# A change to a kernel

A Trainium2 kernel in raw Bass. Each change is traced through the code before it is run; then its result is given, and at the end why.

## The inputs

From the reference program:

~~~python
kernel_name = 'mk_prb_d1_jaxref_r4_78d7f6'
_drawn_inputs = setup_inputs
def setup_inputs(seed: int=0):
    np.random.seed(seed)
    _w = jnp.asarray
    def _L0_attn_setup():
        import jax, jax.numpy as jnp
        import numpy as np
        D_MODEL = 256
        D_STATE = 16
        D_CONV = 4
        EXPAND = 2
        D_INNER = D_MODEL * EXPAND
        B_SZ = 2
        SEQ = 1024
        key = jax.random.key(seed)
        ks = jax.random.split(key, 11)
        rn = lambda i, shape, scale=1.0: jax.random.normal(ks[i], shape, jnp.float32) * scale
        return {'x': rn(0, (B_SZ, SEQ, D_MODEL)), 'W_in': rn(1, (D_MODEL, D_INNER), D_MODEL ** (-0.5)), 'b_in': rn(2, (D_INNER,), 0.01), 'conv_w': rn(3, (D_INNER, 1, D_CONV), 0.1), 'conv_b': rn(4, (D_INNER,), 0.01), 'A': rn(5, (D_STATE, D_STATE), 0.1), 'Bp': rn(6, (D_STATE,)), 'Cp': rn(7, (D_STATE,)), 'Dp': rn(8, (1,)), 'W_out': rn(9, (D_INNER, D_MODEL), D_INNER ** (-0.5)), 'b_out': rn(10, (D_MODEL,), 0.01)}
    _L0_attn_in = _L0_attn_setup()
    def _L0_ffn_setup():
        import jax, jax.numpy as jnp
        import numpy as np
        NUM_HEADS = 16
        TOP_K = 2
        key = jax.random.key(seed)
        ks = jax.random.split(key, 5)
        B, S, D, E = (4, 512, 256, 8)
        scale = 0.02
        return {'x': jax.random.normal(ks[0], (B, S, D), dtype=jnp.float32), 'W_qkv': jax.random.normal(ks[1], (D, 3 * D), dtype=jnp.float32) * scale, 'b_qkv': jnp.zeros((3 * D,), dtype=jnp.float32), 'W_gate': jax.random.normal(ks[2], (D, E), dtype=jnp.float32) * scale, 'b_gate': jnp.zeros((E,), dtype=jnp.float32), 'W_experts': jax.random.normal(ks[3], (E, D, D), dtype=jnp.float32) * scale, 'b_experts': jnp.zeros((E, D), dtype=jnp.float32)}
    _L0_ffn_in = _L0_ffn_setup()
    _d = {'L0_attn_x': _L0_attn_in['x'], 'L0_attn_W_in': _L0_attn_in['W_in'], 'L0_attn_b_in': _L0_attn_in['b_in'], 'L0_attn_conv_w': _L0_attn_in['conv_w'], 'L0_attn_conv_b': _L0_attn_in['conv_b'], 'L0_attn_A': _L0_attn_in['A'], 'L0_attn_Bp': _L0_attn_in['Bp'], 'L0_attn_Cp': _L0_attn_in['Cp'], 'L0_attn_Dp': _L0_attn_in['Dp'], 'L0_attn_W_out': _L0_attn_in['W_out'], 'L0_attn_b_out': _L0_attn_in['b_out'], 'L0_ffn_W_qkv': _L0_ffn_in['W_qkv'], 'L0_ffn_b_qkv': _L0_ffn_in['b_qkv'], 'L0_ffn_W_gate': _L0_ffn_in['W_gate'], 'L0_ffn_b_gate': _L0_ffn_in['b_gate'], 'L0_ffn_W_experts': _L0_ffn_in['W_experts'], 'L0_ffn_b_experts': _L0_ffn_in['b_experts']}
    _x0 = _d['L0_attn_x']
    _d['L0_attn_x'] = jax.random.normal(jax.random.fold_in(jax.random.key(seed), 1), (8, 512, 256), dtype=_x0.dtype)
    del _x0
    return _d
def setup_inputs(seed=0):
    import zlib
    import numpy as np
    out = dict(_drawn_inputs(seed))
    spreads = {'L0_ffn_b_qkv': (0.0, 0.1),
     'L0_ffn_b_gate': (0.0, 0.273),
     'L0_ffn_b_experts': (0.0, 0.361)}
    factors = {'L0_attn_b_in': 8.0, 'L0_attn_b_out': 6.082, 'L0_ffn_W_qkv': 4.433}
    for name, (base, spread) in spreads.items():
        noise = np.random.default_rng([zlib.crc32(name.encode()), seed]).standard_normal(out[name].shape)
        drawn = base * np.exp(spread * noise) if base else spread * noise
        out[name] = jnp.asarray(drawn.astype(out[name].dtype))
    for name, factor in factors.items():
        out[name] = (out[name] * factor).astype(out[name].dtype)
    return out
~~~

## The kernel

This version passes the check below. Parts that the changes do not touch are left out, as marked.

~~~python
from contextlib import ExitStack
import concourse.bass as bass
from concourse import mybir
F32 = mybir.dt.float32
F32R = mybir.dt.float32r
ALU = mybir.AluOpType
ACT = mybir.ActivationFunctionType
AX = mybir.AxisListType
NB = 8
S = 512
D = 256
NG = 4 * NB
# ... lines 13 to 20 stand in the diff
    def name(self, key, sem, value):
        assert key not in self.at, key
        self.at[key] = (sem, value)
class Queue:
    def __init__(self, marks, sem):
        self.marks, self.sem, self.count, self.ops = marks, sem, 0, []
    def do(self, fn, needs=(), tell=None):
        if tell is not None:
            self.count += 1
            self.marks.name(tell, self.sem, self.count)
        self.ops.append((fn, list(needs), self.sem if tell is not None else None, 1))
    def dma(self, fn, needs, tell, sem, counts):
        counts[sem.name] = counts.get(sem.name, 0) + 16
        self.marks.name(tell, sem, counts[sem.name])
        self.ops.append((fn, list(needs), sem, 16))
    def emit(self, eng):
        seen = {}
        for fn, needs, sem, inc in self.ops:
            most = {}
            for key in needs:
                s, v = self.marks.at[key]
# ... lines 42 to 47 left out
            ins = fn(eng)
            if sem is not None:
                ins.then_inc(sem, inc)
def program(nc, x, wqk, bqk, wvg, bv, bg, win, bin_, cw, cb, A, AT, Bp, Cp, Dp, wout, bout, wexp, bexp, out, kd, rd):
    ctx = ExitStack()
    with ctx:
        def sb(name, shape, dt=F32):
            return ctx.enter_context(nc.sbuf_tensor(name, shape, dt))
# ... lines 56 to 62 stand in the diff
        qkh = sb("qkh", [128, 2, 512], F32R)
        qkl = sb("qkl", [128, 2, 512], F32R)
        wqkh = sb("wqkh", [128, 2, 512], F32R)
        wqkl = sb("wqkl", [128, 2, 512], F32R)
        wvh = sb("wvh", [128, 2, 264], F32R)
        wvl = sb("wvl", [128, 2, 264], F32R)
        winh = sb("winh", [128, 2, 512], F32R)
        winl = sb("winl", [128, 2, 512], F32R)
# ... lines 71 to 76 left out
        Bt = sb("Bt", [128, 4, 512])
        V = sb("V", [128, 2, 4, 16, 17])
        acc = sb("acc", [128, 3, 4, 256])
        xTh = sb("xTh", [128, 2, 512], F32R)
        xTl = sb("xTl", [128, 2, 512], F32R)
        xn = sb("xn", [128, 4, 256])
        xh = sb("xh", [128, 1024], F32R)
        xl = sb("xl", [128, 1024], F32R)
        yh = sb("yh", [128, 2, 512], F32R)
        yl = sb("yl", [128, 2, 512], F32R)
        ys = sb("ys", [128, 2, 512])
# ... lines 88 to 94 stand in the diff
        cpad = sb("cpad", [128, 4, 8])
        cT = sb("cT", [8, 512])
        wr = sb("wr", [128, 8])
        mx = sb("mx", [128, 2, 16])
        mh = sb("mh", [16, 128], F32R)
        ml = sb("ml", [16, 128], F32R)
        st6 = sb("st6", [128, 4, 6])
        mv = sb("mv", [128, 4, 2])
        rs = sb("rs", [128, 4])
        ve = sb("ve", [128, 4])
# ... lines 105 to 110 stand in the diff
        cbc = sb("cbc", [128, 4])
        bw = sb("bw", [128, 4, 4])
        G = sb("G", [128, 10, 4, 8])
        g4 = sb("g4", [128, 6, 4])
        am = sb("am", [16, 2, 16])
        Pm = sb("Pm", [16, 2, 32])
        cpc = sb("cpc", [16, 1])
        V0 = th[0:16, :]
        kp = ys[0:1, :, :].rearrange("p a c -> p (a c)")[:, 0:768]
        dpc = sb("dpc", [1, 1])
        xhn = xh[:, :].rearrange("p (a c) -> p a c", a=4)
        xln = xl[:, :].rearrange("p (a c) -> p a c", a=4)
        zh = xh[:, :].rearrange("p (a c) -> p a c", a=2)
        zl = xl[:, :].rearrange("p (a c) -> p a c", a=2)
        Rraw = ys[:, :, :].rearrange("p a c -> p (a c)")[:, 0:640]
        onesf = ot[:, 0:128]
        marks = Marks()
        counts = {}
        PE, DV, AC, PO, SP = (Queue(marks, sem(f"s_{n}")) for n in ("pe", "dve", "act", "pool", "sp"))
# ... lines 130 to 136 left out
        def F(ap):
            return ap.bitcast(F32)
        def dma(q, dst, src, needs, tell, s):
            q.dma(lambda e: e.dma_start(dst, src), needs, tell, s, counts)
        def load_x(b, q=SP):
            dma(q, acc[:, b % 3, :, :], x[b].rearrange("(a p) d -> p a d", p=128),
                [("store", b - 3)] if b >= 3 else [[], [("wl", "we2")], [("wl", "out")]][b], ("x", b), s_x[b % 3])
        def kp_rows(w):
            return w.rearrange("(k p) n -> p k n", p=128)
        stages = [
            ("qk", Pt[:, 0:2, :], wqk, wqkh, wqkl, 1.0),
            ("vg", Pt[:, 2:4, :].rearrange("p a c -> p (a c)")[:, 0:528].rearrange("p (k n) -> p k n", k=2),
# ... lines 149 to 155 stand in the diff
            ("we3", xn[:, :, :].rearrange("p a c -> p (a c)").rearrange("p (k n) -> p k n", k=2),
             wexp[:, 1536:2048], weh[:, :, 1536:2048], wel[:, :, 1536:2048], 1.0),
        ]
        load_x(0)
# ... lines 160 to 166 stand in the diff
        for n, (dst, src) in enumerate(small[:5]):
            dma(PO, dst, src, [], ("c", names[n]), s_c[n])
        for n, (key, stg, src, hi, lo, sc) in enumerate(stages[:7]):
            dma(SP if n % 2 == 0 else AC, stg, kp_rows(src), [], ("w", key), s_w[n])
            if n == 1:
                for i in (5, 6, 7):
                    dma(SP, small[i][0], small[i][1], [], ("c", names[i]), s_c[i])
        for i in range(8, 12):
            dma(SP, small[i][0], small[i][1], [], ("c", names[i]), s_c[i])
        dma(SP, be[:, :], bexp, [], ("c", "be"), s_c[12])
        PO.do(lambda e: e.memset(mhalf[:, :], -0.5), [], ("mhalf",))
        PO.do(lambda e: e.memset(ident[:, :], 0.0), [], ("id0",))
        PO.do(lambda e: e.affine_select(out=ident[:, :], in_=ident[:, :], compare_op=ALU.not_equal, fill=1.0,
                                        base=0, pattern=[[-1, 128]], channel_multiplier=1),
              [("id0",)], ("ident",))
        for k in range(8):
            PO.do(lambda e, k=k: e.memset(wr[:, k:k + 1], float(8 - k)), [], ("wr",) if k == 7 else None)
        PO.do(lambda e: e.memset(kp, 0.0), [], ("kp0",))
        PO.do(lambda e: e.memset(onesf, 1.0), [], ("ones",))
        PO.do(lambda e: e.memset(F(qst[64:96, :, :, :]), 0.0), [("ones",)], ("qpad",))
# ... lines 187 to 194 stand in the diff
                  [("w", key)], ("wh", key))
            h = hi[:, :, :] if key[0:2] != "we" else hi
            lw = lo[:, :, :] if key[0:2] != "we" else lo
            if sc != 1.0:
                for a in range(4):
                    eng.do(lambda e, a=a: e.scalar_tensor_tensor(out=lw[:, a, :], in0=stg[:, a, :], scalar=sc,
                                                                 in1=F(h)[:, a, :], op0=ALU.mult,
                                                                 op1=ALU.subtract),
# ... lines 203 to 208 stand in the diff
            DV.do(lambda e: e.bn_aggr(mv[:, a, :], st6[:, a, :]),
                  [("bn", b, a)] + ([("xn", b - 1, a)] if b else []), ("ag", b, a))
            if a == 3:
                DV.do(lambda e: e.tensor_scalar(ve[:, :], mv[:, :, 1], 1e-5, None, ALU.add),
                      [("ag", b, i) for i in range(4)], ("ve", b))
                PO.do(lambda e: e.tensor_tensor(rs[:, :], ve[:, :], mhalf[:, :], ALU.pow),
                      [("ve", b), ("mhalf",)], ("rs", b))
        def ln_norm(b, a):
            xa = acc[:, b % 3, a, :]
            DV.do(lambda e: e.tensor_scalar(xn[:, a, :], xa, mv[:, a, 0:1], rs[:, a:a + 1],
                                            ALU.subtract, ALU.mult),
                  [("rs", b)] + ([("xl", b - 1, a), ("T", b - 1, 1)] if b else []), ("xn", b, a))
            free = [("Y", b - 1, 3)] if b else []
# ... lines 222 to 232 stand in the diff
        def three(P, pairs, tell, needs, start=True, stop=True):
            n = 3 * len(pairs)
            k = 0
            for (lh, ll), (rh, rl) in pairs:
                for u, v in ((lh, rh), (ll, rh), (lh, rl)):
                    PE.do(lambda e, u=u, v=v, k=k: e.matmul(P, u, v, start=(start and k == 0),
                                                            stop=(stop and k == n - 1)),
                          needs if k == 0 else [], tell if k == n - 1 else None)
                    k += 1
        def unit_T(b, f):
            i, P, needs = bank()
            for a in range(4):
                PE.do(lambda e, a=a: e.transpose(P[:, 128 * a:128 * a + 128], xn[:, a, 128 * f:128 * f + 128],
# ... lines 246 to 254 stand in the diff
        def unit_V(b, a):
            i, P, needs = bank()
# ... lines 257 to 280 stand in the diff
            src, val = 3, "g"
            wrb = wr[:, :].unsqueeze(1).to_broadcast([128, 4, 8])
            for r in range(2):
                step(f"x{r}", lambda e, src=src: e.tensor_reduce(g4[:, 3, :], G[:, src, :, :], AX.X, ALU.max),
                     [val] if r == 0 else [val, "q0"])
# ... lines 286 to 292 stand in the diff
                                                             ALU.is_equal), [f"y{r}"])
                if r == 0:
                    step("d", lambda e: e.scalar_tensor_tensor(out=G[:, 8, :, :], in0=G[:, 6, :, :], scalar=-2.0,
                                                               in1=G[:, 3, :, :], op0=ALU.mult, op1=ALU.add),
# ... lines 297 to 311 stand in the diff
            i, P, needs = bank()
            m = 2 * w + half
            cs = slice(128 * m, 128 * m + 128)
            three(P[:, :], [((wqkh[:, f, cs], wqkl[:, f, cs]), (xTh[:, f, :], xTl[:, f, :])) for f in range(2)],
# ... lines 316 to 326 stand in the diff
            fs = slice(128 * f, 128 * f + 128)
            k = 0
            for c, (lo, n, r) in enumerate(((0, 512, 128), (128, 384, 128), (256, 256, 128), (256, 256, 0))):
                for u, v in ((xhn, Rh), (xln, Rh), (xhn, Rl)):
                    PE.do(lambda e, c=c, lo=lo, n=n, r=r, u=u, v=v, k=k: e.matmul(
                        P[:, lo:lo + n], u[:, c, fs], v[:, r:r + n], start=(k == 0), stop=(k == 11)),
                        needs + [("xh", b, 3), ("xl", b, 3), ("Rh",), ("Rl",)] if k == 0 else [],
# ... lines 334 to 347 stand in the diff
            three(P[:, :], [((winh[:, f, ds], winl[:, f, ds]), (zh[:, f, :], zl[:, f, :])) for f in range(2)],
                  ("Y", b, d), needs + [("zh", b, 0), ("zh", b, 1), ("zl", b, 0), ("zl", b, 1),
# ... lines 350 to 369 stand in the diff
            if half == 1:
# ... lines 371 to 378 stand in the diff
            DV.do(lambda e: e.tensor_scalar(bw[:, d, :], cwc[:, d, :], binc[:, d:d + 1], None, ALU.mult),
                  [("c", "cw"), ("c", "bin")], ("bw", d))
            DV.do(lambda e: e.tensor_scalar(Bt[:, d, :], sr, cbc[:, d:d + 1], None, ALU.mult),
                  [("sr",), ("c", "cb"), ("wl", "we0"), ("wl", "we1")], ("B", d, -1))
            for s in range(4):
                DV.do(lambda e, s=s: e.scalar_tensor_tensor(out=Bt[:, d, s:512], in0=sr[:, 0:512 - s],
                                                            scalar=bw[:, d, 3 - s:4 - s], in1=Bt[:, d, s:512],
                                                            op0=ALU.mult, op1=ALU.add),
                      [("bw", d), ("B", d, s - 1)], ("B", d, s) if s < 3 else ("B", d))
        def unit_O(b, half, a2):
            i, P, needs = bank()
            ready = [("yh", 4 * b + 2 * half + k) for k in range(2)] + [("yl", 4 * b + 2 * half + k) for k in range(2)]
            ready += [("wh", "out"), ("wl", "out")]
            for a in (2 * a2, 2 * a2 + 1):
                o = P[:, 256 * (a % 2):256 * (a % 2) + 256]
                ts = slice(128 * a, 128 * a + 128)
                if half == 0:
                    PE.do(lambda e, a=a, o=o: e.matmul(o, cT[:, 128 * a:128 * a + 128], be[:, :],
                                                       start=True, stop=False),
                          needs + [("cT", b), ("c", "be")])
                three(o, [((yh[:, k, ts], yl[:, k, ts]), (wouth[:, 2 * half + k, :], woutl[:, 2 * half + k, :]))
# ... lines 400 to 408 stand in the diff
            return [last.get((b, a), ("ax", b, a))]
        def unit_M(b, n):
            i, P, needs = bank()
            a, e2 = n // 4, n % 4
            ts = slice(128 * a, 128 * a + 128)
            es = slice(512 * e2, 512 * e2 + 512)
# ... lines 415 to 428 stand in the diff
        def krylov(s):
            i, P, needs = bank()
            m = 1 << s
            pw = Pm[:, s % 2, 0:16]
            pt = Pm[:, s % 2, 16:32]
            need = needs + [("pm", s), ("kv", s - 1) if s else ("c", "Bp")]
            PE.do(lambda e: e.matmul(P[0:16, 0:m], pt, V0[:, 0:m], start=True, stop=True), need,
                  ("kx", s) if s == 8 else None)
            if s < 8:
                PE.do(lambda e: e.matmul(P[0:16, 256:272], pt, pw, start=True, stop=True))
                PE.do(lambda e: e.matmul(P[0:16, 272:288], pw, pt, start=True, stop=True), [], ("kx", s))
                DV.do(lambda e: e.tensor_copy(Pm[:, (s + 1) % 2, :], P[0:16, 256:288]), [("kx", s)],
                      ("pm", s + 1))
            DV.do(lambda e: e.tensor_copy(V0[:, m:2 * m], P[0:16, 0:m]), [("kx", s)], ("kv", s))
            fill["read"][i] = [("kv", s)] + ([("pm", s + 1)] if s < 8 else [])
        def response():
# ... lines 445 to 447 left out
            DV.do(lambda e: e.tensor_copy(kp[:, 256:768], P[0:1, :]), [("kr",), ("kp0",)], ("kp1",))
            DV.do(lambda e: e.tensor_tensor(kp[:, 256:257], kp[:, 256:257], dpc[:, :], ALU.add),
                  [("kp1",), ("c", "Dp")], ("kp",))
            fill["read"][i] = [("kp1",)]
            dma(SP, kd[:, 0:768], kp, [("kp",)], ("kd",), s_k)
            dma(SP, bass.AP(rd.tensor, 0, [[897, 128], [1, 767]]), bass.AP(kd.tensor, 1, [[0, 128], [1, 767]]),
                [("kd",)], ("rd",), s_k)
            dma(SP, Rraw, rd[:, 127:767], [("rd",)], ("Rraw",), s_k)
            AC.do(lambda e: e.copy(Rh[:, :], Rraw), [("Rraw",)], ("Rh",))
            DV.do(lambda e: e.tensor_tensor(Rl[:, :], Rraw, F(Rh[:, :]), ALU.subtract), [("Rh",)], ("Rl",))
        SR = th[:, :]
        def steps():
# ... lines 460 to 464 left out
            DV.do(lambda e: e.tensor_copy(SR, P[:, :]), [("ss",), ("Rl",)], ("sr",))
            fill["read"][i] = [("sr",)]
            marks.at[("s_ready",)] = marks.at[("sr",)]
        def stack(g):
            r, p = g % 3, 64 * (g % 2)
            b, half = g // 4, (g % 4) // 2
            need = [("qkh", b, half, 0), ("qkh", b, half, 1), ("qkl", b, half, 0), ("qkl", b, half, 1)]
            if g >= 3:
                need += [("ST", 16 * (g - 3) + 15)]
            parts = [(qst, 0, qkh, 0), (qst, 1, qkh, 0), (qst, 2, qkl, 0), (qst, 3, qkl, 0),
                     (kst, 0, qkh, 1), (kst, 1, qkl, 1), (kst, 2, qkh, 1), (kst, 3, qkl, 1)]
            for k, (dst, row, src, w) in enumerate(parts):
                dma(SP, F(dst[16 * row:16 * row + 16, r, :, :]), F(src[p:p + 64, w, :]), need, ("st", g, k), s_st[r])
        def scores(n):
            g, j, a = n // 16, n % 16 // 4, n % 4
            r = g % 3
            P = SB[n % 2]
            need = [("mx", n - 2)] if n >= 2 else []
            if n % 16 == 0:
                need += [("st", g, k) for k in range(8)] + [("qpad",), ("kpad",)]
            PE.do(lambda e: e.matmul(P[:, :], qst[0:96, r, j, 128 * a:128 * a + 128], kst[0:96, r, j, :],
                                     start=True, stop=True), need, ("S", n))
            DV.do(lambda e: e.tensor_reduce(mx[:, g % 2, n % 16:n % 16 + 1], P[:, :], AX.X, ALU.max),
                  [("S", n)] + ([("mt", g - 2)] if g >= 2 and n % 16 == 0 else []), ("mx", n))
        def maxima(g):
            i, P, needs = bank()
# ... lines 491 to 497 stand in the diff
            for k, m in enumerate((mh, ml)):
                dma(SP, F(qst[96 + k:97 + k, g % 3, :, :]), F(m[:, :]), [("ml", g)]
                    + ([("ST", 16 * (g - 3) + 15)] if g >= 3 else []), ("mr", g, k), s_m[g % 3])
        def turned(n):
            g, a, j = n // 16, n % 16 // 4, n % 4
            r = g % 3
            P = TB[n % 2]
            need = [("ex", n - 2)] if n >= 2 else []
            if n % 16 == 0:
                need += [("mr", g, 0), ("mr", g, 1), ("kneg",)]
# ... lines 508 to 526 stand in the diff
            i, P, needs = bank()
            for a in range(4):
                PE.do(lambda e, a=a: e.transpose(P[:, 128 * a:128 * a + 128], ot[:, 128 * a:128 * a + 128],
# ... lines 530 to 551 stand in the diff
        common = [(10, unit_QK, 1, 0), (14, unit_QK, 1, 1), (18, unit_M, 7), (19, unit_M, 8), (21, unit_M, 9),
                  (22, unit_M, 10), (24, unit_M, 11), (25, unit_M, 12), (27, unit_M, 13), (28, unit_M, 14),
                  (30, unit_M, 15)]
        usual = [(-32, unit_T, 0), (-31, unit_T, 1), (-29, unit_Z, 0), (-28, unit_Z, 1), (-25, unit_V, 0),
                 (-24, unit_V, 1), (-23, unit_V, 2), (-22, unit_V, 3), (-21, unit_QK, 0, 0), (-19, unit_QK, 0, 1),
                 (-17, unit_Y, 0), (-15, unit_C), (-14, unit_Y, 1), (-12, unit_M, 0), (-10, unit_M, 1),
# ... lines 558 to 576 stand in the diff
            put(-39, 1, ln_norm, 0, a)
        put(-39, 2, split, 0, DV)
        put(-39, 2, split, 1, DV)
        def we3():
            key, stg, src, hi, lo, sc = stages[7]
            dma(SP, stg, kp_rows(src), [("T", 0, 1), ("xl", 0, 3)], ("w", key), s_w[7])
        put(-30, 9, we3)
# ... lines 584 to 594 stand in the diff
            put(16 * g + 15 + PV_LAG + 1, 3, outputs_a, g)
            put(16 * g + 15 + PV_LAG + 2, 4, outputs_b, g)
        for n in range(NI):
# ... lines 598 to 605 stand in the diff
        @block.tensor
        def _(e):
            PE.emit(e)
        @block.vector
        def _(e):
            DV.emit(e)
        @block.scalar
        def _(e):
            AC.emit(e)
        @block.gpsimd
        def _(e):
            PO.emit(e)
        @block.sync
        def _(e):
            SP.emit(e)
def kernel(**inputs):
# ... lines 622 to 630 left out
    lay = {
        "x": t["L0_attn_x"],
        "wqk": heads(wqkv[:, 0:512]),
        "bqk": heads(bqkv[0:512]).reshape(4, 128).T,
        "wvg": _np.concatenate([wqkv[:, 512:768], t["L0_ffn_W_gate"]], axis=1),
        "bv": _np.broadcast_to(bqkv[512:768], (128, 256)),
# ... lines 637 to 652 left out
    arrays, args = {}, []
    for name, a in lay.items():
        a = _np.ascontiguousarray(a)
        arrays[f"in_{name}"] = a
        args.append(nc.dram_tensor(f"in_{name}", a.shape, _mybir.dt.from_np(a.dtype), kind="ExternalInput").ap())
# ... lines 658 to 663 left out
~~~

## The check

Each version is built for the chip and then run in the instruction-level simulator with its race detector on. The run must end, and the outputs must be finite and agree with the reference within bounds. A version can fail by a data race, a semaphore race, a deadlock, NaN or inf, wrong values, a read of memory that it has not written, or a refusal by the build. The simulator fills memory that was never written with NaN and refuses most reads of bytes that still belong to an earlier tile.

## Change 1, to the kernel above

~~~diff
--- before.py
+++ after.py
@@ -13,8 +13,8 @@
 NI = 16 * NG
 ST_LAG = 21
 PV_LAG = ST_LAG + 3
-NP = 6
-NE = 8
+NP = 5
+GSTEP = 3
 class Marks:
     def __init__(self):
         self.at = {}
@@ -56,7 +56,7 @@
         def sem(name):
             return ctx.enter_context(nc.semaphore(name))
         PS = [ctx.enter_context(nc.psum_tensor(f"PS{i}", [128, 512], F32)) for i in range(8)]
-        SB, TB, OB, FB = PS[0:2], PS[2:4], PS[4:6], PS[6:8]
+        SB, TB, OB, FB = PS[0:2], PS[2:4], PS[4], PS[5:8]
         qst = sb("qst", [98, 3, 4, 512], F32R)
         kst = sb("kst", [98, 3, 4, 512], F32R)
         Pt = sb("Pt", [128, NP, 512])
@@ -88,7 +88,6 @@
         th = sb("th", [128, 512])
         ot = sb("ot", [128, 512])
         ident = sb("ident", [128, 128])
-        bvb = sb("bvb", [128, 256])
         boutb = sb("boutb", [128, 256])
         bgb = sb("bgb", [128, 8])
         be = sb("be", [8, 256])
@@ -105,6 +104,8 @@
         mhalf = sb("mhalf", [128, 4])
         rc = sb("rc", [128, 16])
         at = sb("at", [128, 256])
+        mt = sb("mt", [128, 2, 2, 256])
+        bvb = at[:, :]
         bq = sb("bq", [128, 4])
         binc = sb("binc", [128, 4])
         cwc = sb("cwc", [128, 4, 4])
@@ -149,7 +150,7 @@
              wvg, wvh, wvl, 1.0),
             ("we0", Bt[:, 0:2, :], wexp[:, 0:512], weh[:, :, 0:512], wel[:, :, 0:512], 1.0),
             ("we1", Bt[:, 2:4, :], wexp[:, 512:1024], weh[:, :, 512:1024], wel[:, :, 512:1024], 1.0),
-            ("in", Pt[:, 4:6, :], win, winh, winl, 1.0),
+            ("in", mt[:, :, :, :].rearrange("p a b c -> p a (b c)"), win, winh, winl, 1.0),
             ("out", acc[:, 2, :, :], wout, wouth, woutl, 0.5),
             ("we2", acc[:, 1, :, :].rearrange("p a c -> p (a c)").rearrange("p (k n) -> p k n", k=2),
              wexp[:, 1024:1536], weh[:, :, 1024:1536], wel[:, :, 1024:1536], 1.0),
@@ -160,7 +161,7 @@
         small = [
             (am[:, 0, :], A), (am[:, 1, :], AT), (V0[:, 0:1], Bp.rearrange("(p o) -> p o", o=1)),
             (cpc[:, :], Cp.rearrange("(p o) -> p o", o=1)), (dpc[:, :], Dp.rearrange("(p o) -> p o", o=1)),
-            (bq[:, :], bqk), (bvb[:, :], bv), (bgb[:, :], bg),
+            (bq[:, :], bqk), (bvb, bv), (bgb[:, :], bg),
             (binc[:, :], bin_), (cwc[:, :, :], cw), (cbc[:, :], cb), (boutb[:, :], bout),
         ]
         names = ["A", "AT", "Bp", "Cp", "Dp", "bq", "bv", "bg", "bin", "cw", "cb", "bout"]
@@ -187,8 +188,7 @@
         PO.do(lambda e: e.memset(F(kst[64:96, :, :, :]), 0.0), [("qpad",)], ("kpad",))
         PO.do(lambda e: e.memset(F(kst[96:98, :, :, :]), -1.0), [("kpad",)], ("kneg",))
         PO.do(lambda e: e.memset(V[:, :, :, :, 16:17], 1.0), [("kneg",)], ("vone",))
-        for i in range(2):
-            DV.do(lambda e, i=i: e.memset(OB[i][:, :], 0.0), [], ("oz", i))
+        DV.do(lambda e: e.memset(OB[:, :], 0.0), [], ("oz",))
         def split(n, eng):
             key, stg, src, hi, lo, sc = stages[n]
             AC.do(lambda e: e.activation(hi[:, :, :] if key[0:2] != "we" else hi, stg, ACT.Copy, scale=sc),
@@ -203,6 +203,8 @@
                            [("wh", key)], ("wl", key) if a == 3 else None)
             else:
                 eng.do(lambda e: e.tensor_tensor(lw, stg, F(h), ALU.subtract), [("wh", key)], ("wl", key))
+        PO.do(lambda e: e.tensor_tensor(boutb[:, :], boutb[:, :], bvb, ALU.add), [("c", "bout"), ("c", "bv")],
+              ("bsum",))
         def ln_stats(b, a):
             xa = acc[:, b % 3, a, :]
             DV.do(lambda e: e.bn_stats(st6[:, a, :], xa), [("x", b)], ("bn", b, a))
@@ -222,11 +224,17 @@
             PO.do(lambda e: e.tensor_copy(xhn[:, a, :], xn[:, a, :]), [("xn", b, a)] + free, ("xh", b, a))
             PO.do(lambda e: e.tensor_tensor(xln[:, a, :], xn[:, a, :], F(xhn[:, a, :]), ALU.subtract),
                   [("xh", b, a)], ("xl", b, a))
-            PO.do(lambda e: e.tensor_tensor(xa, xa, boutb[:, :], ALU.add), [("xn", b, a), ("c", "bout")],
+            PO.do(lambda e: e.tensor_tensor(xa, xa, boutb[:, :], ALU.add), [("xn", b, a), ("bsum",)],
                   ("ax", b, a))
-        fill = {"n": 0, "read": [[], []]}
+        plan = {}
+        now = [0]
+        def put(s, order, fn, *args):
+            plan.setdefault(s, []).append((order, len(plan[s]) if s in plan else 0, fn, args))
+        def later(k, order, fn, *args):
+            put(now[0] + k, order, fn, *args)
+        fill = {"n": 0, "read": [[], [], []]}
         def bank():
-            i = fill["n"] % 2
+            i = fill["n"] % 3
             fill["n"] += 1
             needs, fill["read"][i] = fill["read"][i], []
             return i, FB[i], needs
@@ -246,9 +254,11 @@
                                                  ident[:, :]),
                       needs + [("xn", b, a), ("ident",)], ("T", b, f) if a == 3 else None)
             free = [("M", b - 1, 15), ("QK", b - 1, 1, 1)] if b else []
-            AC.do(lambda e: e.copy(xTh[:, f, :], P[:, :]), [("T", b, f)] + free, ("xTh", b, f))
-            DV.do(lambda e: e.tensor_tensor(xTl[:, f, :], P[:, :], F(xTh[:, f, :]), ALU.subtract),
-                  [("xTh", b, f)], ("xTl", b, f))
+            def read():
+                AC.do(lambda e: e.copy(xTh[:, f, :], P[:, :]), [("T", b, f)] + free, ("xTh", b, f))
+                DV.do(lambda e: e.tensor_tensor(xTl[:, f, :], P[:, :], F(xTh[:, f, :]), ALU.subtract),
+                      [("xTh", b, f)], ("xTl", b, f))
+            later(1, 1, read)
             fill["read"][i] = [("xTl", b, f)]
         def xT_ready(b):
             return [("xTh", b, 0), ("xTh", b, 1), ("xTl", b, 0), ("xTl", b, 1)]
@@ -257,24 +267,28 @@
             ts = slice(128 * a, 128 * a + 128)
             three(P[:, 0:264], [((xTh[:, f, ts], xTl[:, f, ts]), (wvh[:, f, :], wvl[:, f, :])) for f in range(2)],
                   ("V", b, a), needs + xT_ready(b) + [("wh", "vg"), ("wl", "vg")])
-            DV.do(lambda e: e.tensor_tensor(V[:, b % 2, a, :, 0:16],
-                                            P[:, 0:256].rearrange("p (h d) -> p h d", h=16),
-                                            bvb[:, :].rearrange("p (h d) -> p h d", h=16), ALU.add),
-                  [("V", b, a), ("c", "bv")] + ([("PV", 64 * (b - 2) + 63)] if b >= 2 else []), ("Vs", b, a))
-            DV.do(lambda e: e.tensor_tensor(G[:, 0, a, :], P[:, 256:264], bgb[:, :], ALU.add),
-                  [("V", b, a), ("c", "bg")] + ([("g", b - 1, "c")] if b else []), ("lg", b, a))
-            fill["read"][i] = [("Vs", b, a), ("lg", b, a)]
-            if a == 3:
-                gate(b)
+            def read():
+                AC.do(lambda e: e.copy(V[:, b % 2, a, :, 0:16], P[:, 0:256].rearrange("p (h d) -> p h d", h=16)),
+                      [("V", b, a)] + ([("PV", 64 * (b - 2) + 63)] if b >= 2 else []), ("Vs", b, a))
+                DV.do(lambda e: e.tensor_tensor(G[:, 0, a, :], P[:, 256:264], bgb[:, :], ALU.add),
+                      [("Vs", b, a), ("c", "bg")] + ([("g", b - 1, "c")] if b else []), ("lg", b, a))
+                if a == 3:
+                    gate(b)
+            later(1, 1, read)
+            fill["read"][i] = [("lg", b, a)]
         def gate(b):
             def bc(v):
                 return v.unsqueeze(2).to_broadcast([128, 4, 8])
+            count = [0]
+            def stage(q, *args):
+                count[0] += 1
+                later(1 + count[0] // GSTEP, 3, q.do, *args)
             def step(key, fn, needs):
-                DV.do(fn, [("g", b, k) for k in needs], ("g", b, key))
-            DV.do(lambda e: e.tensor_reduce(g4[:, 0, :], G[:, 0, :, :], AX.X, ALU.max),
+                stage(DV, fn, [("g", b, k) for k in needs], ("g", b, key))
+            stage(DV, lambda e: e.tensor_reduce(g4[:, 0, :], G[:, 0, :, :], AX.X, ALU.max),
                   [("lg", b, a) for a in range(4)], ("g", b, "m"))
             step("s", lambda e: e.tensor_tensor(G[:, 1, :, :], G[:, 0, :, :], bc(g4[:, 0, :]), ALU.subtract), ["m"])
-            AC.do(lambda e: e.activation(G[:, 2, :, :], G[:, 1, :, :], ACT.Exp), [("g", b, "s")], ("g", b, "e"))
+            stage(AC, lambda e: e.activation(G[:, 2, :, :], G[:, 1, :, :], ACT.Exp), [("g", b, "s")], ("g", b, "e"))
             step("z", lambda e: e.tensor_reduce(g4[:, 1, :], G[:, 2, :, :], AX.X, ALU.add), ["e"])
             step("r", lambda e: e.reciprocal(g4[:, 2, :], g4[:, 1, :]), ["z"])
             step("g", lambda e: e.tensor_tensor(G[:, 3, :, :], G[:, 2, :, :], bc(g4[:, 2, :]), ALU.mult), ["r"])
@@ -286,7 +300,7 @@
                 step(f"q{r}", lambda e, src=src: e.tensor_tensor(G[:, 4, :, :], G[:, src, :, :],
                                                                  bc(g4[:, 3, :]), ALU.is_ge),
                      [f"x{r}"] + (["k0"] if r else []))
-                DV.do(lambda e: e.tensor_tensor(G[:, 5, :, :], G[:, 4, :, :], wrb, ALU.mult),
+                stage(DV, lambda e: e.tensor_tensor(G[:, 5, :, :], G[:, 4, :, :], wrb, ALU.mult),
                       [("g", b, f"q{r}"), ("wr",)], ("g", b, f"w{r}"))
                 step(f"y{r}", lambda e: e.tensor_reduce(g4[:, 4, :], G[:, 5, :, :], AX.X, ALU.max), [f"w{r}"])
                 step(f"k{r}", lambda e, r=r: e.tensor_tensor(G[:, 6 + r, :, :], G[:, 5, :, :], bc(g4[:, 4, :]),
@@ -297,15 +311,15 @@
                          ["k0"])
                     src, val = 8, "d"
             step("t", lambda e: e.tensor_tensor(G[:, 9, :, :], G[:, 6, :, :], G[:, 7, :, :], ALU.add), ["k1"])
-            free = [("M", b - 1, 15), ("g", b - 1, "u"), ("Ms", b - 1, 15)] if b else []
-            DV.do(lambda e: e.tensor_tensor(cpad[:, :, :], G[:, 3, :, :], G[:, 9, :, :], ALU.mult),
+            free = [("M", b - 1, 15), ("g", b - 1, "u"), ("Mc", b - 1, 15, 1)] if b else []
+            stage(DV, lambda e: e.tensor_tensor(cpad[:, :, :], G[:, 3, :, :], G[:, 9, :, :], ALU.mult),
                   [("g", b, "t")] + free, ("g", b, "c"))
         def unit_C(b):
             i, P, needs = bank()
             for a in range(4):
                 PE.do(lambda e, a=a: e.transpose(P[0:8, 128 * a:128 * a + 128], cpad[:, a, :], ident[:, :]),
                       needs + [("g", b, "c"), ("ident",)] if a == 0 else [], ("g", b, "u") if a == 3 else None)
-            DV.do(lambda e: e.tensor_copy(cT[:, :], P[0:8, :]),
+            later(1, 1, AC.do, lambda e: e.copy(cT[:, :], P[0:8, :]),
                   [("g", b, "u")] + ([("O", b - 1, 0, 1)] if b else []), ("cT", b))
             fill["read"][i] = [("cT", b)]
         def unit_QK(b, half, w):
@@ -316,11 +330,13 @@
                   ("QK", b, half, w), needs + xT_ready(b) + [("wh", "qk"), ("wl", "qk")])
             g = 4 * b + 2 * half
             free = [("st", g - 1, k) for k in range(8)] if g else []
-            AC.do(lambda e: e.activation(qkh[:, w, :], P[:, :], ACT.Identity, bias=bq[:, m:m + 1]),
-                  [("QK", b, half, w), ("c", "bq")] + free, ("qkh", b, half, w))
-            DV.do(lambda e: e.scalar_tensor_tensor(out=qkl[:, w, :], in0=P[:, :], scalar=bq[:, m:m + 1],
-                                                   in1=F(qkh[:, w, :]), op0=ALU.add, op1=ALU.subtract),
-                  [("qkh", b, half, w), ("c", "bq")] + free, ("qkl", b, half, w))
+            def read():
+                AC.do(lambda e: e.activation(qkh[:, w, :], P[:, :], ACT.Identity, bias=bq[:, m:m + 1]),
+                      [("QK", b, half, w), ("c", "bq")] + free, ("qkh", b, half, w))
+                later(0, 6, DV.do, lambda e: e.scalar_tensor_tensor(
+                    out=qkl[:, w, :], in0=P[:, :], scalar=bq[:, m:m + 1], in1=F(qkh[:, w, :]), op0=ALU.add,
+                    op1=ALU.subtract), [("qkh", b, half, w), ("c", "bq")] + free, ("qkl", b, half, w))
+            later(1, 1, read)
             fill["read"][i] = [("qkl", b, half, w)]
         def unit_Z(b, f):
             i, P, needs = bank()
@@ -334,14 +350,15 @@
                         ("Z", b, f) if k == 11 else None)
                     k += 1
             fill["read"][i] = [("zl", b, f)]
+            fill["z", f] = P
+            def read(g):
+                Q = fill["z", g]
+                AC.do(lambda e: e.copy(zh[:, g, :], Q[:, :]), [("Z", b, 0), ("Z", b, 1)], ("zh", b, g))
+                DV.do(lambda e: e.tensor_tensor(zl[:, g, :], Q[:, :], F(zh[:, g, :]), ALU.subtract),
+                      [("zh", b, g)], ("zl", b, g))
             if f == 1:
                 for g in range(2):
-                    j = (i + 1 + g) % 2
-                    Q = FB[j]
-                    AC.do(lambda e, g=g, Q=Q: e.copy(zh[:, g, :], Q[:, :]), [("Z", b, 0), ("Z", b, 1)],
-                          ("zh", b, g))
-                    DV.do(lambda e, g=g, Q=Q: e.tensor_tensor(zl[:, g, :], Q[:, :], F(zh[:, g, :]), ALU.subtract),
-                          [("zh", b, g)], ("zl", b, g))
+                    later(1, 1 + 4 * g, read, g)
         def unit_Y(b, d):
             i, P, needs = bank()
             ds = slice(128 * d, 128 * d + 128)
@@ -350,20 +367,21 @@
                                         ("wh", "in"), ("wl", "in")])
             y = ys[:, d % 2, :]
             prev = ("y", b, d - 2) if d >= 2 else (("y", b - 1, d + 2) if b else ("s_ready",))
-            DV.do(lambda e: e.scalar_tensor_tensor(out=y, in0=P[:, :], scalar=cwc[:, d, 3:4], in1=Bt[:, d, :],
+            later(1, 1, DV.do,
+                  lambda e: e.scalar_tensor_tensor(out=y, in0=P[:, :], scalar=cwc[:, d, 3:4], in1=Bt[:, d, :],
                                                    op0=ALU.mult, op1=ALU.add),
                   [("Y", b, d), ("B", d), prev, ("c", "cw")], ("v", b, d, 0))
             for s in (1, 2, 3):
-                DV.do(lambda e, s=s: e.scalar_tensor_tensor(out=y[:, s:512], in0=P[:, 0:512 - s],
+                later(1 + s // 2, 5 if s % 2 else 1, DV.do, lambda e, s=s: e.scalar_tensor_tensor(out=y[:, s:512], in0=P[:, 0:512 - s],
                                                             scalar=cwc[:, d, 3 - s:4 - s], in1=y[:, s:512],
                                                             op0=ALU.mult, op1=ALU.add),
                       [("v", b, d, s - 1)], ("v", b, d, s))
             fill["read"][i] = [("v", b, d, 3)]
             n = 4 * b + d
             last = ("yl", n - 1) if n else None
-            AC.do(lambda e: e.activation(th[:, :], y, ACT.Tanh, scale=0.5),
+            later(3, 1, AC.do, lambda e: e.activation(th[:, :], y, ACT.Tanh, scale=0.5),
                   [("v", b, d, 3)] + ([last, ("yh", n - 1)] if last else [("B", k) for k in range(4)]), ("th", b, d))
-            DV.do(lambda e: e.scalar_tensor_tensor(out=th[:, :], in0=th[:, :], scalar=1.0, in1=y,
+            later(3, 5, DV.do, lambda e: e.scalar_tensor_tensor(out=th[:, :], in0=th[:, :], scalar=1.0, in1=y,
                                                    op0=ALU.add, op1=ALU.mult), [("th", b, d)], ("y", b, d))
             hb, half = d % 2, d // 2
             free = []
@@ -371,8 +389,8 @@
                 free = [("O", b, 0, 0), ("O", b, 0, 1)]
             elif b:
                 free = [("O", b - 1, 1, 0), ("O", b - 1, 1, 1)]
-            AC.do(lambda e: e.copy(yh[:, hb, :], th[:, :]), [("y", b, d)] + free, ("yh", n))
-            PO.do(lambda e: e.tensor_tensor(yl[:, hb, :], th[:, :], F(yh[:, hb, :]), ALU.subtract),
+            later(4, 1, AC.do, lambda e: e.copy(yh[:, hb, :], th[:, :]), [("y", b, d)] + free, ("yh", n))
+            later(4, 5, PO.do, lambda e: e.tensor_tensor(yl[:, hb, :], th[:, :], F(yh[:, hb, :]), ALU.subtract),
                   [("yh", n)] + free, ("yl", n))
         def bias_tile(d):
             sr = SR
@@ -400,9 +418,11 @@
                           for k in range(2)],
                       ("O", b, half, a2) if a % 2 else None, needs + ready, start=(half == 1))
             v = acc[:, b % 3, 2 * a2:2 * a2 + 2, :].rearrange("p a c -> p (a c)")
-            DV.do(lambda e: e.tensor_tensor(v, P[:, :], v, ALU.add),
-                  [("O", b, half, a2)] + grown(b, 2 * a2) + grown(b, 2 * a2 + 1), ("Os", b, half, a2))
-            last[(b, 2 * a2)] = last[(b, 2 * a2 + 1)] = ("Os", b, half, a2)
+            def read():
+                DV.do(lambda e: e.tensor_tensor(v, P[:, :], v, ALU.add),
+                      [("O", b, half, a2)] + grown(b, 2 * a2) + grown(b, 2 * a2 + 1), ("Os", b, half, a2))
+                last[(b, 2 * a2)] = last[(b, 2 * a2 + 1)] = ("Os", b, half, a2)
+            later(1, 1, read)
             fill["read"][i] = [("Os", b, half, a2)]
         last = {}
         def grown(b, a):
@@ -415,14 +435,20 @@
             three(P[:, :], [((xTh[:, f, ts], xTl[:, f, ts]), (weh[:, f, es], wel[:, f, es])) for f in range(2)],
                   ("M", b, n), needs + xT_ready(b) + [("wh", f"we{e2}"), ("wl", f"we{e2}")])
             v = acc[:, b % 3, a, :]
+            t = n % 2
+            def scale(k):
+                free = [("Ms", b, n - 2, k)] if n > 1 else ([("Ms", b - 1, n + 14, k)] if b else [("wh", "in"), ("wl", "in")])
+                AC.do(lambda e: e.activation(mt[:, t, k, :], P[:, 256 * k:256 * k + 256], ACT.Copy,
+                                             scale=cpad[:, a, 2 * e2 + k:2 * e2 + k + 1]),
+                      [("M", b, n), ("g", b, "c")] + free, ("Mc", b, n, k))
+            def add(k):
+                PO.do(lambda e: e.tensor_tensor(v, v, mt[:, t, k, :], ALU.add),
+                      [("Mc", b, n, k)] + grown(b, a), ("Ms", b, n, k))
+                last[(b, a)] = ("Ms", b, n, k)
             for k in range(2):
-                tell = ("Ms", b, n) if k else ("Ms0", b, n)
-                DV.do(lambda e, k=k: e.scalar_tensor_tensor(out=v, in0=P[:, 256 * k:256 * k + 256],
-                                                            scalar=cpad[:, a, 2 * e2 + k:2 * e2 + k + 1], in1=v,
-                                                            op0=ALU.mult, op1=ALU.add),
-                      [("M", b, n), ("g", b, "c")] + grown(b, a), tell)
-                last[(b, a)] = tell
-            fill["read"][i] = [("Ms", b, n)]
+                later(1, 1 + 4 * k, scale, k)
+                later(2, 1 + 4 * k, add, k)
+            fill["read"][i] = [("Mc", b, n, 1)]
         for k in range(2):
             AC.do(lambda e, k=k: e.activation(Pm[:, 0, 16 * k:16 * k + 16], am[:, k, :], ACT.Tanh),
                   [("c", "A"), ("c", "AT")], ("pm", 0) if k else None)
@@ -491,7 +517,7 @@
             PE.do(lambda e: e.transpose(P[0:16, 0:128], mx[:, g % 2, :], ident[:, :]),
                   needs + [("mx", 16 * g + 15), ("ident",)], ("mt", g))
             free = [("mr", g - 1, 0), ("mr", g - 1, 1)] if g else []
-            DV.do(lambda e: e.tensor_copy(mh[:, :], P[0:16, 0:128]), [("mt", g)] + free, ("mh", g))
+            AC.do(lambda e: e.copy(mh[:, :], P[0:16, 0:128]), [("mt", g)] + free, ("mh", g))
             DV.do(lambda e: e.tensor_tensor(ml[:, :], P[0:16, 0:128], F(mh[:, :]), ALU.subtract), [("mh", g)],
                   ("ml", g))
             fill["read"][i] = [("ml", g)]
@@ -508,19 +534,19 @@
             PE.do(lambda e: e.matmul(P[:, :], kst[0:98, r, j, 128 * a:128 * a + 128], qst[0:98, r, j, :],
                                      start=True, stop=True), need, ("ST", n))
             AC.do(lambda e: e.activation(Pt[:, n % NP, :], P[:, :], ACT.Exp, scale=0.25),
-                  [("ST", n)] + ([("PV", n - NP)] if n >= NP else [("wl", "qk"), ("wl", "vg"), ("wl", "in")]),
+                  [("ST", n)] + ([("PV", n - NP)] if n >= NP else [("wl", "qk"), ("wl", "vg")]),
                   ("ex", n))
         def values(n):
             g, a, j = n // 16, n % 16 // 4, n % 4
             b, h = g // 4, 4 * (g % 4) + j
-            O = OB[g % 2]
+            O = OB
             need = [("ex", n)]
             if n % 16 == 0:
-                need += [("Vs", b, 3), ("vone",), ("oz", g % 2)] + ([("oc", g - 2)] if g >= 2 else [])
+                need += [("Vs", b, 3), ("vone",), ("oz",)] + ([("oc", g - 1)] if g else [])
             PE.do(lambda e: e.matmul(O[32 * j:32 * j + 17, :], V[:, b % 2, a, h, :], Pt[:, n % NP, :],
                                      start=(a == 0), stop=(a == 3)), need, ("PV", n))
         def outputs_a(g):
-            AC.do(lambda e: e.copy(ot[:, :], OB[g % 2][:, :]),
+            AC.do(lambda e: e.copy(ot[:, :], OB[:, :]),
                   [("PV", 16 * g + 15)] + ([("ox", g - 1)] if g else [("ss",)]), ("oc", g))
         def outputs_b(g):
             b = g // 4
@@ -530,22 +556,20 @@
                                                  ident[:, :]),
                       needs + [("oc", g)] if a == 0 else [], ("ox", g) if a == 3 else None)
             O4 = P[:, :].rearrange("p (a c) -> p a c", c=32)
-            DV.do(lambda e: e.reciprocal(rc[:, :].unsqueeze(2), O4[:, :, 16:17]),
+            later(1, 1, DV.do, lambda e: e.reciprocal(rc[:, :].unsqueeze(2), O4[:, :, 16:17]),
                   [("ox", g)] + ([("an", g - 1)] if g else []), ("rc", g))
-            DV.do(lambda e: e.tensor_tensor(at[:, :].rearrange("p (a c) -> p a c", c=16), O4[:, :, 0:16],
+            later(1, 5, DV.do, lambda e: e.tensor_tensor(at[:, :].rearrange("p (a c) -> p a c", c=16), O4[:, :, 0:16],
                                             rc[:, :].unsqueeze(2).to_broadcast([128, 16, 16]), ALU.mult),
-                  [("rc", g)] + ([("ad", g - 1)] if g else []), ("an", g))
+                  [("rc", g)] + ([("ad", g - 1)] if g else [("bsum",)]), ("an", g))
             fill["read"][i] = [("an", g)]
             c = 64 * (g % 4)
             v = acc[:, b % 3, :, c:c + 64]
-            PO.do(lambda e: e.tensor_tensor(v, v, at[:, :].rearrange("p (a c) -> p a c", a=4), ALU.add),
-                  [("an", g)] + [k for a in range(4) for k in grown(b, a)], ("ad", g))
+            later(2, 3, lambda: PO.do(
+                lambda e: e.tensor_tensor(v, v, at[:, :].rearrange("p (a c) -> p a c", a=4), ALU.add),
+                [("an", g)] + [k for a in range(4) for k in grown(b, a)], ("ad", g)))
             if g % 4 == 3:
-                dma(SP, out[b].rearrange("(a p) d -> p a d", p=128), acc[:, b % 3, :, :],
+                later(3, 3, dma, SP, out[b].rearrange("(a p) d -> p a d", p=128), acc[:, b % 3, :, :],
                     [("ad", g - k) for k in range(4)], ("store", b), s_o)
-        plan = {}
-        def put(s, order, fn, *args):
-            plan.setdefault(s, []).append((order, len(plan[s]) if s in plan else 0, fn, args))
         def units(b, table):
             for s, fn, *args in table:
                 put(64 * b + s, 5, fn, b, *args)
@@ -558,19 +582,20 @@
                  (-8, unit_M, 2), (-6, unit_O, 0, 0), (-4, unit_O, 0, 1), (-3, unit_M, 3), (-1, unit_Y, 2),
                  (1, unit_M, 4), (3, unit_Y, 3), (5, unit_M, 5), (7, unit_M, 6), (12, unit_O, 1, 0),
                  (16, unit_O, 1, 1)] + common
-        first = [(-32, unit_T, 0), (-31, unit_T, 1), (-25, unit_V, 0), (-26, unit_QK, 0, 0), (-27, unit_QK, 0, 1),
-                 (-24, unit_V, 1), (-23, unit_V, 2), (-22, unit_V, 3), (2, unit_C), (1, unit_M, 0), (3, unit_M, 1),
-                 (4, unit_M, 2), (5, unit_Z, 0), (6, unit_Z, 1), (7, unit_M, 3), (8, unit_Y, 0), (9, unit_M, 4),
-                 (11, unit_Y, 1), (13, unit_M, 5), (15, unit_M, 6), (16, unit_O, 0, 0), (17, unit_O, 0, 1),
-                 (17, unit_Y, 2), (20, unit_Y, 3), (23, unit_O, 1, 0), (25, unit_O, 1, 1)] + common
+        first = [(-32, unit_T, 0), (-31, unit_T, 1), (-30, unit_QK, 0, 0), (-29, unit_QK, 0, 1), (-28, unit_V, 0),
+                 (-27, unit_V, 1), (-26, unit_V, 2), (-25, unit_V, 3), (-15, unit_C), (2, unit_M, 0), (3, unit_M, 1),
+                 (4, unit_M, 2), (6, unit_M, 3), (8, unit_M, 4), (11, unit_M, 5), (13, unit_M, 6), (17, unit_Z, 0),
+                 (18, unit_Z, 1), (20, unit_Y, 0), (22, unit_Y, 1), (25, unit_Y, 2), (26, unit_O, 0, 0),
+                 (27, unit_O, 0, 1), (29, unit_Y, 3), (34, unit_O, 1, 0), (35, unit_O, 1, 1)] + common
         units(0, first)
-        for b in range(1, NB):
+        units(1, [(s + (4 if s < -20 else 0), *rest) for s, *rest in usual])
+        for b in range(2, NB):
             units(b, usual)
         for b in range(1, NB):
             put(64 * b - 70 if b > 1 else -10, 0, load_x, b)
             for a in range(4):
-                put(64 * b - 46 + a, 6, ln_stats, b, a)
-                put(64 * b - 42 + 2 * a, 6, ln_norm, b, a)
+                put(64 * b - 46 + a + (6 if b == 1 else 0), 6, ln_stats, b, a)
+                put(64 * b - 42 + 2 * a + (5 if b == 1 else 0), 6, ln_norm, b, a)
         for a in range(4):
             put(-40, 1, ln_stats, 0, a)
         for a in range(4):
@@ -584,11 +609,11 @@
         for k, n in enumerate((2, 3, 4, 5, 6, 7)):
             put(-20 + k, 3, split, n, DV if n in (5,) else PO)
         for s in range(9):
-            put(-33 + s if s < 2 else -33 + s, 7, krylov, s)
-        put(-22, 7, response)
-        put(-1, 7, steps)
+            put(1 + s, 7, krylov, s)
+        put(10, 7, response)
+        put(16, 1, steps)
         for d in range(4):
-            put(4 + d, 6, bias_tile, d)
+            put(17 + d, 6, bias_tile, d)
         for g in range(NG):
             put(max(16 * g - 11, -11) if g > 1 else (-11 if g == 0 else 0), 1, stack, g)
             put(16 * g + 17, 4, maxima, g)
@@ -598,8 +623,9 @@
             put(n, 2, scores, n)
             put(n + ST_LAG, 2, turned, n)
             put(n + PV_LAG, 2, values, n)
-        for s in sorted(plan):
-            for order, k, fn, args in sorted(plan[s], key=lambda t: t[:2]):
+        while plan:
+            now[0] = min(plan)
+            for order, k, fn, args in sorted(plan.pop(now[0]), key=lambda t: t[:2]):
                 fn(*args)
         SP.do(lambda e: e.nop(), [("store", NB - 1)])
         block = ctx.enter_context(nc.Block())
~~~

### Trace

1. The hunks in order.
- `NP` goes 6 to 5 and `NE` goes; `GSTEP = 3` comes.
- PSUM: `OB` becomes PS[4], `FB` becomes PS[5:8].
- `bvb` becomes an alias of `at`; `mt` [128,2,2,256] is new and stages "in".
- `bsum` on Pool adds `bvb` into `boutb`; `ln_norm` adds that sum.
- `bank()` rotates over three banks; `put`/`later` defer the readers of each unit.
- V is copied by ScalarE, and the gate chain is spread over slots.
- M is scaled by ScalarE into `mt`, then added by Pool.
- `values` and `outputs_a` use one `OB`.
- The schedules change, and krylov, response, steps and bias_tile move later; the emission loop drains `plan` with `min`.

2. Deferred readers and `bank()`. Needs are resolved at emission from `marks.at`, so a key named later is legal. The danger is queue order: PE may wait on a mark whose producer's own queue sits behind something waiting on PE. With three banks, `fill["read"][i]` is set at once to the final reader key. In `unit_M` at slot s, `scale(0)` and `scale(1)` land at s+1, and `add` at s+2. A bank is reused three units later, by a PE instruction in a later slot or possibly the same slot.

3. Can a PE instruction be placed so that an earlier-emitted wait depends on it? The dense stretch for b=0 is -32, -31, -30, -29, -28, -27, -26, -25, one unit per slot. T0 takes bank 0, T1 bank 1, QK00 bank 2, QK01 bank 0. QK01 at -29 needs `xTl` 0, emitted at -31. Closed.

4. `unit_Z` uses two banks and its readers need both Z marks. For b=0, Z0 is at 17 and Z1 at 18; the reads come at 19 and 23. Slot 17 also holds `maxima` of g=0 (order 4), before Z0 (order 5). `common` has M7 at 18, placed after Z1 in slot 18, then M8 at 19, Y0 at 20. Taking Z0 in bank i and Z1 in i+1, M7 takes i+2, M8 takes i and must wait for `zl` 0, whose read is emitted in slot 19. The order there is read (1), then M8 (5). Closed.

5. Next in that run is Y0 at slot 20, taking i+1 and needing ("zl",0,1), emitted by `read(1)` at 19+4=... `later(1, 1 + 4 * g, read, g)` has k=1 and order 1+4g. Both reads therefore sit in slot 19, with orders 1 and 5; step 4's 23 was wrong. M8 and that read share order 5 and are ranked by insertion; M8 needs only `zl` 0, which has order 1. Y0 in slot 20 follows both. Closed.

6. `Y` readers are longer. For s=1, `later(1+0, 5)`; s=2, `later(2, 1)`; s=3, `later(2, 5)`. So `v3` is emitted at slot+2, order 5, and if a bank taken at slot t is taken again before that on PE, PE waits for a DVE op emitted later. Y0 at 20 (i+1), M9 at 21 (i+2), M10 at 22 and Y1 at 22. Within slot 22, Y1 is listed before `common`, so Y1 takes i, M10 takes i+1. M10 waits for Y0's `v3`, emitted at slot 22, order 5. That DVE op needs only `v2` and Y0's PE matmul, both earlier. A DVE instruction ahead of it needing a PE instruction behind M10 would close a cycle. Slot 22's order 1 to 2 DVE ops need S(22) and earlier PE marks, all before M10 in PE. Closed.

7. At slot 24, M11 takes i+2. M12 at 25 follows Y2 at 25: Y2 takes i, needing Y1's `v3` (slot 24); M12 takes i+1. At 26 `outputs`: PV_LAG = 24, so `outputs_a(0)` is at 40, `outputs_b(0)` at 41. At 26, O00 takes i+2, O01 at 27 takes i, needing Y2's `v3` at slot 27 order 5, inserted in slot 25 or 26. O00 needs `yh` 0 and 1 and `yl`; Y1's `yl` is emitted at 22+4 = 26 order 5. The Pool and ScalarE ops for it stand behind nothing that waits on O00: `yl` 1 needs `yh` 1, from th 1. Y2's `later` 3 gives th 2 in slot 28. Closed.

8. Is O01 then waiting while DVE's `v3` of Y2 is behind anything that waits on O01? Y2's `v0` needs `prev` = ("y",0,0), DVE at slot 23. Closed. The `Os` read of O00 in slot 27 order 1 needs O00. `grown` is called at emission and finds the most recent `last`.

9. `last` ordering. M's `add` runs on Pool at slot+2 and sets `last`; `Os` at slot+1 on DVE. Each calls `grown` when emitted, then updates, so `acc` updates chain in emission order. But `last` is keyed (b,a), and the attention add touches columns of all four a without updating `last`. In `outputs_b`, `ad` waits for `grown` of all a, but a later `Ms` or `Os` waits only on the older `last`. For b=0, `ad` 0 is emitted at slot 43; the last M (30) adds at 32 and O11 (35) at 36. For usual b, O11 is at 16, also before `ad` at 43. All dense updates end before the first `ad`, and the ads follow on Pool through ("ad", g-1) on `an`. Closed.

10. `mt` reuse. `scale(k)` for n waits on ("Ms", b, n-2, k), Pool emitted at (slot of n-2)+2, order 1+4k. M0 at 2, M1 at 3, M2 at 4, with M2's scale at 5 and M0's adds at 4. M7 at 18 and M8 at 19, M9 at 21 are no denser. Block b's n=0,1 wait on b-1's 14 and 15. "in" staging: `free` for n=0,1 waits for `wh`, `wl` "in"; for n=1 `n > 1` is false, so it does too. The DMA into `mt` needs nothing first. Closed.

11. `cpad` reuse: `free` has ("Mc", b-1, 15, 1), ScalarE, in order, so the earlier scales are complete only by ScalarE's order on the increment; the mark value is cumulative and covers them. M15 of b-1 is at 30 and block b's gate starts at 64b-22+2, after 64(b-1)+31. Closed.

12. Gate placement. `stage` counts 1 upwards and is called inside `read`, at now = V3+1. The calls are m, s, e, z, r, g (6), then per r x, q, w, y, k (10), d (1), t and c: 19. c lands at later 1+19//3 = 7. For b=0, V3 at -25 gives -24+7 = -17, and C is at -15. For b=1, V3 at -22+(−22 < -20, so +4) = -18, read -17, c at -10, but C is at -15. `units(1, ...)` moves only s < -20, so C stays at 64-15 = 49 while c is emitted at 54. PE at slot 49 waits on ("g",1,"c"), with the DVE instruction emitted at slot 54.

13. Does that close a cycle? For usual b≥2: V3 -22, read -21, c -14, C -15. C is one slot ahead of c as well. Between C in PE and c in DVE, DVE emits at slot 64b-15+1 order 2 `mx` n, which waits on ("S", n), a PE matmul in slot 64b-14, after C in PE. In slot 64b-14 the gate's c has order 3 and `scores` order 2. So DVE meets `mx` of n = 64b-14 before c; that needs S(64b-14), which is behind C's transpose on PE. C waits for c. Both queues are in order. For b=1: DVE meets `mx` 50 before c at 54, PE meets C at 49 before S(50).

14. Re-check the counts. V3 in `usual` is `(-22, unit_V, 3)`, and s = -22 < -20 becomes -18, slot 46. Its `read` is in slot 47. `count[0]` reaches 19, `1 + 19 // 3` = 7, slot 54. C's entry `(-15, unit_C)` is slot 49. Even if d were not counted, 18//3 = 6 gives the same 7. No printed line moves C past the gate. Lines 257 to 311 in the diff show every `step` going through `stage`.

15. Needs are looked up in `marks.at` only in `emit`, after all queues are built, so no KeyError arises there and the wait value is real: `need` of ("g",1,"c") is a DVE count past `mx` 50. PE cannot reach S(50) without it. The cycle holds on any timing, since PE, DVE each emit their list in order with blocking waits.

16. Other places: `bvb` read by `bsum`, and `at` first written after ("bsum",). `OB` reuse waits ("oc", g-1), ScalarE emitted at 16g+PV_LAG in slot 16(g-1)+40 order 3, while `values` n=16g is in slot 16g+24 = the same slot, order 2. PE waits there on `oc` while ScalarE has only `ex` of earlier-emitted ST in front. No cycle. Space: `mt` adds 4 KiB, `Pt` loses 2 KiB, `bvb` loses 1 KiB, a net growth of 1 KiB, small.

17. Forecast. No value or race fault was found that would be met earlier. The wait of `unit_C` for block 1 on a gate result queued behind a score maximum that itself waits on PE behind `unit_C` stops both queues for ever, on every schedule.

Verdict before the run: it deadlocks (chance of passing: 4 in 100).

### Result

The version was refused by the build.

~~~text
AssertionError: ran out of SBUF while allocating tensor G (dt.float32[128, 10, 4, 8]); need 1280B, have 928B (base=228416, top=229344)
  line 687, in kernel: program(nc, *args, o, kd, rd)
  line 114, in program: G = sb("G", [128, 10, 4, 8])
  line 55, in sb: return ctx.enter_context(nc.sbuf_tensor(name, shape, dt))
~~~

## Trying a fix

G is [128, 10, 4, 8] in fp32, 1280 B per partition, and only 229344 - 228416 = 928 B remain. `mt` adds 4096 B; `Pt` gives back 2048 B and `bvb` 1024 B. That nets 1024 B, which step 16 called small. A repair must recover 1024 B. `mh` and `ml` (512 B each) fit into `at`: `maxima` precedes `an` in each period, but the sharing needs waits both ways. Two deadlocks lie behind. Step 13 holds: C precedes c. For block 1, `ln_stats` a=3 and `ln_norm` a=0 both land in slot 27 with order 6; the norm was put first, so DVE waits for `rs` before emitting its source. `GSTEP` 5, C four slots later and norm offset 6 mend these.

~~~diff
--- before.py
+++ after.py
@@ -15,5 +15,5 @@
 PV_LAG = ST_LAG + 3
 NP = 5
-GSTEP = 3
+GSTEP = 5
 class Marks:
     def __init__(self):
@@ -96,6 +96,7 @@
         wr = sb("wr", [128, 8])
         mx = sb("mx", [128, 2, 16])
-        mh = sb("mh", [16, 128], F32R)
-        ml = sb("ml", [16, 128], F32R)
+        atr = sb("atr", [128, 256], F32R)
+        mh = atr[0:16, 0:128]
+        ml = atr[0:16, 128:256]
         st6 = sb("st6", [128, 4, 6])
         mv = sb("mv", [128, 4, 2])
@@ -104,5 +105,5 @@
         mhalf = sb("mhalf", [128, 4])
         rc = sb("rc", [128, 16])
-        at = sb("at", [128, 256])
+        at = atr[:, :].bitcast(F32)
         mt = sb("mt", [128, 2, 2, 256])
         bvb = at[:, :]
@@ -517,5 +518,7 @@
             PE.do(lambda e: e.transpose(P[0:16, 0:128], mx[:, g % 2, :], ident[:, :]),
                   needs + [("mx", 16 * g + 15), ("ident",)], ("mt", g))
-            free = [("mr", g - 1, 0), ("mr", g - 1, 1)] if g else []
+            free = [("mr", g - 1, 0), ("mr", g - 1, 1)] if g else [("bsum",)]
+            if g >= 2:
+                free += [("ad", g - 2)]
             AC.do(lambda e: e.copy(mh[:, :], P[0:16, 0:128]), [("mt", g)] + free, ("mh", g))
             DV.do(lambda e: e.tensor_tensor(ml[:, :], P[0:16, 0:128], F(mh[:, :]), ALU.subtract), [("mh", g)],
@@ -561,5 +564,6 @@
             later(1, 5, DV.do, lambda e: e.tensor_tensor(at[:, :].rearrange("p (a c) -> p a c", c=16), O4[:, :, 0:16],
                                             rc[:, :].unsqueeze(2).to_broadcast([128, 16, 16]), ALU.mult),
-                  [("rc", g)] + ([("ad", g - 1)] if g else [("bsum",)]), ("an", g))
+                  [("rc", g)] + ([("ad", g - 1)] if g else [("bsum",)])
+                  + ([("mr", g + 1, 0), ("mr", g + 1, 1)] if g < NG - 1 else []), ("an", g))
             fill["read"][i] = [("an", g)]
             c = 64 * (g % 4)
@@ -589,5 +593,5 @@
                  (27, unit_O, 0, 1), (29, unit_Y, 3), (34, unit_O, 1, 0), (35, unit_O, 1, 1)] + common
         units(0, first)
-        units(1, [(s + (4 if s < -20 else 0), *rest) for s, *rest in usual])
+        units(1, [(s + (4 if s < -20 or s == -15 else 0), *rest) for s, *rest in usual])
         for b in range(2, NB):
             units(b, usual)
@@ -596,5 +600,5 @@
             for a in range(4):
                 put(64 * b - 46 + a + (6 if b == 1 else 0), 6, ln_stats, b, a)
-                put(64 * b - 42 + 2 * a + (5 if b == 1 else 0), 6, ln_norm, b, a)
+                put(64 * b - 42 + 2 * a + (6 if b == 1 else 0), 6, ln_norm, b, a)
         for a in range(4):
             put(-40, 1, ln_stats, 0, a)
~~~

The space total returns to that of the passing kernel. The gate's c now lands in slot 64b-17 for later blocks and slot 51 for block 1, ahead of C in slots 64b-15 and 53. The shared bytes wait for `bsum`, `ad` of g-2 and `mr` of g+1, all emitted earlier. Remaining risks are a refusal of the fp32 view of `atr`, and a further race or cycle in the many deferred readers that the refused build concealed. Chance of passing: 70 in 100.

The patched version deadlocked.

~~~text
DeadlockException: Deadlock detected!
simulate(): machine quiescent with 59 timeline(s) still parked — deadlock:
  core 0 I-10678: parked on SemWait { wait: SyncWait { sync_type: semaphore, id: 101, ant_name: Some("s_dve"), wait_mode: sem_ge_imm, wait_value: Some(205), wait_reg: None }, receive_overhead_ns: 0 }
  core 0 I-5300: parked on SemWait { wait: SyncWait { sync_type: semaphore, id: 100, ant_name: Some("s_pe"), wait_mode: sem_ge_imm, wait_value: Some(131), wait_reg: None }, receive_overhead_ns: 7 }
  core 0 I-5302: parked on DeviceAcquire { device: Engine { engine: DVE, component: WAIT_STAGE }, role: OTHER, parts: DeviceParts { mask: 65535, mode: 0 } }
  core 0 I-5304: parked on DeviceAcquire { device: Engine { engine: DVE, component: WAIT_STAGE }, role: OTHER, parts: DeviceParts { mask: 65535, mode: 0 } }
[cut]
~~~

### A second try, on top of the first

The refusal is gone; a deadlock that it hid shows. The message is cut and leaves the PE's wait unprinted. The loop over n puts values(16), turned(19), scores(40) into slot 40 in that order, all of order 2. The likely count of PE marks gives 131 to S(40), which parks DVE; 205 is likely ("ml", 2) on SP. PE stands at PV(16), which waits for ("oc", 0) because change 1 made `OB` one bank. `outputs_a(0)` has order 3 in slot 40, so its copy sits behind ex(19) on ScalarE. ex(19) waits for ST(19), behind PV(16) on PE. Step 16 took ST to come first. The copy must precede that exponential; order 1 supplies this for every g and keeps the single bank.

~~~diff
--- before.py
+++ after.py
@@ -622,5 +622,5 @@
             put(max(16 * g - 11, -11) if g > 1 else (-11 if g == 0 else 0), 1, stack, g)
             put(16 * g + 17, 4, maxima, g)
-            put(16 * g + 15 + PV_LAG + 1, 3, outputs_a, g)
+            put(16 * g + 15 + PV_LAG + 1, 1, outputs_a, g)
             put(16 * g + 15 + PV_LAG + 2, 4, outputs_b, g)
         for n in range(NI):
~~~

`outputs_a` at order 1 waits only for PV(16g+15), one slot earlier, and ("ox", g-1), fifteen slots earlier (for g = 0 ("ss",), from slot 16), so PV of the next group can start before ST in its slot. Bank rotation is unchanged. The other bank, `mt`, gate and `at` waits of block 1 were retraced with PV, ST, S order and found no cycle. A race or a later cycle could still show, since no run has passed slot 40. Chance of passing: 80 in 100.

The patched version passed the check.

The pass confirms that moving `outputs_a` to order 1 ends the second run's deadlock; the patched version was not run on a chip. The patch cures both faults shown and gives up `GSTEP = 3`. Three deadlocks, not two, lay behind the refusal. The `GSTEP`, C and `ln_norm` edits are not proven singly. "Must recover 1024 B" is false: 1768 − 928 = 840 B before rounding. The mark counts guess at left-out lines.

## Why change 1 failed

Capacity decides the refusal: every tensor up to the last must fit in the partition, a limit that the message gives. The passing kernel reached `G` with 1952 B left and needed 1768 B from there on, so at most 184 B were spare. The message's top, 229344, lies 32 B below 224 KiB, the active size per partition on the Trainium skill's page "SBUF — State Buffer"; the page leaves about 208 KiB of it usable after the scratch for DMA descriptors.

The second fault follows from queue order: each engine takes its list in order with blocking waits, so a wait may not depend on work queued behind it on any engine of the chain. Before the change, two `OB` banks protected these lines: group g waited for the copy of group g − 2, long since queued.

On a chip. The build refuses this version, so no program exists and nothing reaches a chip.

The trace in hindsight. Step 16 went wrong twice. In "a net growth of 1 KiB, small" the arithmetic was right, but the free space was assumed and never formed. It also closed the `OB` reuse with "only `ex` of earlier-emitted ST in front", though the printed loop puts `values(16)` ahead of `turned(19)` in that slot.

The cycle of steps 12 to 15 recounts correctly, but no run met it: the build stopped first, and the first patch moved both sides. The trace also missed the order of `ln_stats` and `ln_norm` in slot 27. Step 17 expected a deadlock and missed the earlier failure, at the build.

To carry over. When a change adds an SBUF tensor to a kernel that is nearly full, sum the bytes per partition through the last allocation against the usable size, even if the net growth is only 1 KiB. When it also removes a buffer, list the work of each slot in the order in which the loop puts it before calling a wait closed.
